# A change to a kernel

A Trainium2 kernel in raw Bass. Each change is traced through the code before it is run; then its result is given, and at the end why.

## The inputs

From the reference program:

~~~python
kernel_name = 'mk_macaron_d1_jaxref_r8_6ac093'
~~~

The reference program's inputs, by name, type and shape:

~~~text
L0_attn_x: float32 [1, 2048, 256]
L0_attn_ln1_w: float32 [256]
L0_attn_ln1_b: float32 [256]
L0_attn_ln2_w: float32 [256]
L0_attn_ln2_b: float32 [256]
L0_attn_time_decay: float32 [256]
L0_attn_time_first: float32 [256]
L0_attn_tmk: float32 [256]
L0_attn_tmv: float32 [256]
L0_attn_tmr: float32 [256]
L0_attn_Wk: float32 [256, 256]
L0_attn_Wv: float32 [256, 256]
L0_attn_Wr: float32 [256, 256]
L0_attn_Wo: float32 [256, 256]
L0_attn_cmk: float32 [256]
L0_attn_cmr: float32 [256]
L0_attn_Wck: float32 [1024, 256]
L0_attn_Wcv: float32 [256, 1024]
L0_attn_Wcr: float32 [256, 256]
L0_ffn_lut: float32 [16]
L0_ffn_gate_idx: int32 [688, 256]
L0_ffn_up_idx: int32 [688, 256]
L0_ffn_down_idx: int32 [256, 688]
~~~

## The kernel

This version passes the check below. Parts that the changes do not touch are left out, as marked.

~~~python
from contextlib import ExitStack
import concourse.bass as bass
from concourse import mybir
P = 128
F32 = mybir.dt.float32
F32R = mybir.dt.float32r
I32 = mybir.dt.int32
ALU = mybir.AluOpType
ACT = mybir.ActivationFunctionType
T, C, I, H = 2048, 256, 688, 1024
EPS = 1e-5
NEG_INF = -1e38
CT = 256
NC = T // CT
TT = CT // P
KC = C // P
W = TT * C
IP = 3
KI = 2 * IP
IPAD = KI * P
ILAST = I - (KI - 1) * P
KH = H // P
HP = KH // 2
HID = KH + 2
LUT = 16
PARAMS = ["ln1_w", "ln1_b", "ln2_w", "ln2_b", "time_decay", "time_first", "tmk", "tmv", "tmr", "cmk", "cmr"]
SQUARE = ["Wk", "Wv", "Wr", "Wo", "Wcr"]
LOOP0, LOOP1 = 4, NC
def need(eng, sem, value):
    if isinstance(value, int) and value <= 0:
        return
    eng.wait_ge(sem, value)
def upto(per, index, count):
    if isinstance(count, int) and count <= 0:
        return 0
    return per * (count - 1) + index + 1
def build(nc, x, params, lut, idx_gate, idx_up, idx_down, square, wck, wcv, out):
    with ExitStack() as ctx:
        def sb(name, shape, dt=F32):
            return ctx.enter_context(nc.sbuf_tensor(name, [P, *shape], dt))
        def sem(name):
            return ctx.enter_context(nc.semaphore(name))
        gu = [[ctx.enter_context(nc.psum_tensor(f"gu{i}{j}", [P, 2, CT], F32)) for j in range(2)] for i in range(2)]
        bankA = ctx.enter_context(nc.psum_tensor("bankA", [P, 2, CT], F32))
        bankB = ctx.enter_context(nc.psum_tensor("bankB", [P, 2, CT], F32))
        bankC = ctx.enter_context(nc.psum_tensor("bankC", [P, 2, CT], F32))
        bankT = ctx.enter_context(nc.psum_tensor("bankT", [P, 2, CT], F32))
# ... lines 48 to 50 left out
        w_sq = [sb(f"w_sq{s}", [len(SQUARE), KC, C], F32R) for s in ("_hi", "_lo")]
# ... lines 52 to 60 left out
        mhalf, eps, minus = sb("mhalf", [TT]), sb("eps", [TT]), sb("minus", [TT])
        x_in = sb("x_in", [TT, C])
        z03_tok = sb("z03_tok", [TT, C])
        z12_tok = sb("z12_tok", [TT, C])
        z0 = [sb(f"z0{s}", [KC, CT], F32R) for s in ("_hi", "_lo")]
# ... lines 66 to 69 left out
        EARLY = len(SQUARE) * W + KC * H + KH * C + W
        with nc.sbuf_tensor("early", [P, EARLY], F32) as early:
            pass
        mix = [sb(f"mix{s}", [3, KC, CT], F32R) for s in ("_hi", "_lo")]
        cmix = [sb(f"cmix{s}", [2, KC, CT], F32R) for s in ("_hi", "_lo")]
        att = [sb(f"att{s}", [KC, CT], F32R) for s in ("_hi", "_lo")]
        z3 = [sb(f"z3{s}", [KC, CT], F32R) for s in ("_hi", "_lo")]
        st6 = sb("st6", [4, TT, 6])
        mv = sb("mv", [4, TT, 2])
        veps = sb("veps", [4, TT])
        rstd = sb("rstd", [4, TT])
        nbias = sb("nbias", [4, TT])
        nmean = sb("nmean", [4, TT])
        veps2, scale2, shift2 = (sb(n, [2, TT]) for n in ("veps2", "scale2", "shift2"))
        DECODE = 2 * KC * I + KI * C + 2 * 8 * W
        region = sb("region", [DECODE])
        at = [0]
        def take(*shape):
            n = 1
            for s in shape:
                n *= s
            v = region[:, at[0]:at[0] + n]
            at[0] += n
            if len(shape) == 2:
                v = v.rearrange("p (a b) -> p a b", a=shape[0])
            if len(shape) == 3:
                v = v.rearrange("p (a b c) -> p a b c", a=shape[0], b=shape[1])
            return v
# ... lines 98 to 111 left out
        er = take(KC, CT)
        kv_m = take(KC, CT)
        n1 = take(KC, CT)
        n2 = take(KC, CT)
# ... lines 116 to 119 left out
        th = take(TT, C)
# ... lines 121 to 129 left out
        s_x, s_out = sem("s_x"), sem("s_out")
        g_ident, g_clear, g_leaf, g_wlo = (sem(f"g_{n}") for n in ("ident", "clear", "leaf", "wlo"))
        v_init, v_clear, v_lutd, v_bit, v_mask, v_sel, v_raw = (sem(f"v_{n}") for n in ("init", "clear", "lutd", "bit", "mask", "sel", "raw"))
# ... lines 133 to 138 left out
        a_zh = {k: sem(f"a_zh{k}") for k in (0, 3)}
        v_zl = {k: sem(f"v_zl{k}") for k in (0, 3)}
        p_t = [sem(f"p_t{k}") for k in range(4)]
        p_gu, a_sil, v_h, a_hh, g_hl = ([sem(f"{n}{s}") for s in "AC"] for n in ("p_gu", "a_sil", "v_h", "a_hh", "g_hl"))
        p_dn = [sem(f"p_dn{s}") for s in "AC"]
        v_x1, v_out = sem("v_x1"), sem("v_out")
        a_cy1, a_xn1, v_dx1 = sem("a_cy1"), sem("a_xn1"), sem("v_dx1")
        v_xm, a_xmh, v_xml = sem("v_xm"), sem("a_xmh"), sem("v_xml")
        p_k, p_v, p_r = sem("p_k"), sem("p_v"), sem("p_r")
        v_cyw, v_pp, v_ng, a_er, a_re, a_ex = (sem(n) for n in ("v_cyw", "v_pp", "v_ng", "a_er", "a_re", "a_ex"))
        v_m, v_ab, v_n1, v_n2, g_d1, v_n, g_dn, v_de, v_rc, v_at, v_atl = (
            sem(n) for n in ("v_m", "v_ab", "v_n1", "v_n2", "g_d1", "v_n", "g_dn", "v_de", "v_rc", "v_at", "v_atl"))
        a_ath = sem("a_ath")
        p_wo, v_x2 = sem("p_wo"), sem("v_x2")
        a_cy2, a_xn2, v_dx2 = sem("a_cy2"), sem("a_xn2"), sem("v_dx2")
        v_cm, a_cmh, v_cml = sem("v_cm"), sem("a_cmh"), sem("v_cml")
        p_cr, a_th = sem("p_cr"), sem("a_th")
        p_ck, a_rl, v_h2, a_h2h, g_h2l = (sem(n) for n in ("p_ck", "a_rl", "v_h2", "a_h2h", "g_h2l"))
        p_cv, v_t3, v_x3 = sem("p_cv"), sem("v_t3"), sem("v_x3")
        def pcol(name, k):
            return par[:, PARAMS.index(name), k:k + 1]
        def flat(t):
            return t[:].rearrange("p a b -> p (a b)") if len(t.shape) == 3 else t
        def ck_bank(p):
            return gu[BANKS[TILES.index(("M", p))]][p % 2]
        TILES = [("M", 0), ("M", 1), ("M", 2), ("M", 3), ("A", 0), ("A", 1), ("A", 2), ("C", 0), ("C", 1), ("C", 2)]
        BANKS = [0, 0, 1, 1, 0, 1, 0, 1, 0, 1]
        SLOTS = [i % 2 for i in range(len(TILES))]
        PLACES = [1, 2, 3, 4, 0, 1, 2, 3, 4, 0]
        LAG = {"A": 0, "M": 2, "C": 2}
        def hid_at(stage, k):
            return 2 * PLACES[TILES.index((stage, k // 2))] + k % 2
        def hid_pair(tile):
            q = 2 * PLACES[TILES.index(tile)]
            return slice(q, q + 2)
        def last_user(slot_of, tile, it):
            i = TILES.index(tile)
            for back, js in ((0, range(i - 1, -1, -1)), (1, range(len(TILES) - 1, -1, -1))):
                for j in js:
                    c = it - back - LAG[TILES[j][0]]
                    there = 0 <= c < NC if isinstance(c, int) else True
                    if slot_of[j] == slot_of[i] and there:
                        return TILES[j], c
            return None
        product_of = {"A": v_h[0], "C": v_h[1], "M": v_h2}
        lo_of = {"A": g_hl[0], "C": g_hl[1], "M": g_h2l}
        def wait_slot(eng, slot_of, tile, it, sem_of):
            before = last_user(slot_of, tile, it)
            if before is not None:
                (stage, p), c = before
                need(eng, sem_of[stage], upto(HP if stage == "M" else IP, p, c + 1))
# ... lines 190 to 197 left out
        NSL, NGU = len(slices), 2 * IP
        ACT_LEAVES = 4
# ... lines 200 to 202 left out
        NRAW = len(raws)
        def two(t, cols):
            return t[:, 0:2 * cols].rearrange("p (k c) -> p k c", k=2)
        block = ctx.enter_context(nc.Block())
        @block.sync
        def _(sp):
            sp.dma_start(lutb[:], lut).then_inc(l_lut, 16)
            def load_x(a):
                need(sp, v_x1, a)
                sp.dma_start(x_in[:], x[bass.ds(a * CT, CT), :].rearrange("(t p) c -> p t c", p=P)).then_inc(s_x, 16)
            for p in range(IP):
                c0, c1 = p * 2 * P, min((p + 1) * 2 * P, I)
# ... lines 215 to 228 left out
            def store(d):
                sp.wait_ge(v_out, d + 1)
                sp.dma_start(out[bass.ds(d * CT, CT), :].rearrange("(t p) c -> p t c", p=P), out_sb).then_inc(s_out, 16)
            for a in range(1, LOOP0):
# ... lines 233 to 241 left out
        def _(pe):
            def product(parts, lo_waits, terms):
                for half in range(2):
                    if half == 1:
                        for s, v in lo_waits:
                            pe.wait_ge(s, v)
                    for n, (o, weight, acts, stationary) in enumerate(terms):
                        for w, x in (((0, 0), (1, 0)) if half == 0 else ((0, 1),)):
                            l, m = (weight[w], acts[x]) if stationary == "weight" else (acts[x], weight[w])
                            first = half == 0 and n == 0 and w == 0 and parts[0]
                            last = half == 1 and n == len(terms) - 1 and parts[1]
                            mm = pe.matmul(o, l, m, start=first, stop=last, skip_group_check=True)
                return mm
            def feat(bank, weight, cols, acts):
                return [(bank[:, i, :], [u[:, k, c0:c0 + P] for u in weight], [h[:, k, :] for h in acts], "weight")
                        for i, c0 in enumerate(cols) for k in range(KC)]
            def tok(bank, weight, acts, tiles):
                return [(bank[:, t, :], [u[:, kw, :] for u in weight], [h[:, ka, t * P:(t + 1) * P] for h in acts], "acts")
                        for kw, ka in tiles for t in range(TT)]
            def transposes(k, c, src, free_sem, free_count):
                pe.wait_ge(a_z[k], c + 1)
                need(pe, free_sem, free_count)
                for t in range(TT):
                    for f in range(KC):
                        mm = pe.transpose(bankT[:, f, t * P:(t + 1) * P], src[:, t, f * P:(f + 1) * P], ident[:])
                mm.then_inc(p_t[k], 1)
            def kvr(b):
                for j, (bank, done, free_sem, count) in enumerate((
                        (bankA, p_k, a_th, b),
                        (bankB, p_v, v_x1, b + 1),
                        (bankC, p_r, v_out, b - 1))):
                    pe.wait_ge(a_xmh, upto(3, j, b + 1))
                    need(pe, free_sem, count)
                    product((True, True), [(v_xml, upto(3, j, b + 1))],
                            feat(bank, [w[:, j] for w in w_sq], (0, P), [h[:, j] for h in mix])).then_inc(done, 1)
            def cv(c, free_sem, count):
                pe.wait_ge(free_sem, count)
                for g in range(HP):
                    pe.wait_ge(a_h2h, upto(HP, g, c + 1))
                    mm = product((g == 0, g == HP - 1), [(g_h2l, upto(HP, g, c + 1))],
                                 tok(bankA, w_cv, hid, [(k, hid_at("M", k)) for k in (2 * g, 2 * g + 1)]))
                mm.then_inc(p_cv, 1)
            def gate_up(tile, c, it):
                s, p = "AC".index(tile[0]), tile[1]
                bank, z = gu[BANKS[TILES.index(tile)]], (z0, z3)[s]
                wait_slot(pe, BANKS, tile, it, product_of)
                for m, w in enumerate((w_gate, w_up)):
                    lo_waits = [(v_zl[(0, 3)[s]], c + 1)] if p == 0 and m == 0 else []
                    mm = product((True, True), lo_waits, feat(bank[m], w, (2 * p * P, (2 * p + 1) * P), z))
                mm.then_inc(p_gu[s], 1)
            def down(s, c, bank, pairs):
                for p in pairs:
                    pe.wait_ge(a_hh[s], upto(IP, p, c + 1))
                    mm = product((p == 0, p == IP - 1), [(g_hl[s], upto(IP, p, c + 1))],
                                 tok(bank, w_down, hid, [(k, hid_at("AC"[s], k)) for k in (2 * p, 2 * p + 1)]))
                if pairs[-1] == IP - 1:
                    mm.then_inc(p_dn[s], 1)
            def att_out(b, free_sem, count):
                pe.wait_ge(a_ath, b + 1)
                pe.wait_ge(free_sem, count)
                product((True, True), [(v_atl, b + 1)], tok(bankA, [w[:, 3] for w in w_sq], att, [(k, k) for k in range(KC)])
                        ).then_inc(p_wo, 1)
            def cr(c):
                pe.wait_ge(a_cmh, upto(2, 0, c + 1))
                pe.wait_ge(v_x2, c + 1)
                product((True, True), [(v_cml, upto(2, 0, c + 1))],
                        tok(bankA, [w[:, 4] for w in w_sq], [h[:, 0] for h in cmix], [(k, k) for k in range(KC)])
                        ).then_inc(p_cr, 1)
            def ck(c, g, it):
                if g == 0:
                    pe.wait_ge(a_cmh, upto(2, 1, c + 1))
                if g % 2 == 0:
                    wait_slot(pe, BANKS, ("M", g), it, product_of)
                product((True, True), [(v_cml, upto(2, 1, c + 1))] if g == 0 else [],
                        feat(ck_bank(g), w_ck, (2 * g * P, (2 * g + 1) * P), [h[:, 1] for h in cmix])).then_inc(p_ck, 1)
            def iteration(it, A, B, C_, D):
                a, b, c, d = it, it - 1, it - 2, it - 3
                if D:
                    pe.wait_ge(a_er, c + 1 if C_ else NC)
                    down(1, d, bankC, (0, 1))
                if B:
                    transposes(1, b, z12_tok, *((a_xn2, c + 1) if C_ else (a_xn2, 0)))
                if D:
                    down(1, d, bankC, (2,))
                if A:
                    transposes(0, a, z03_tok, a_xn1, b + 1)
                if C_:
                    cr(c)
                    for g in range(HP):
                        ck(c, g, it)
                if A:
                    if A and not B:
                        pe.wait_ge(a_whi, 2)
                        pe.wait_ge(g_wlo, 2)
                    pe.wait_ge(a_zh[0], a + 1)
                    gate_up(("A", 0), a, it)
                if B:
                    if B and not C_:
                        pe.wait_ge(v_raw, NRAW)
                    kvr(b)
                if C_:
                    cv(c, *((v_ng, b + 1) if B else (a_th, c + 1)))
                if A:
                    for p in (1, 2):
                        if A and not B:
                            pe.wait_ge(a_whi, 2 * p + 2)
                            pe.wait_ge(g_wlo, 2 * p + 2)
                        gate_up(("A", p), a, it)
                if C_:
                    transposes(3, c, z03_tok, *((v_zl[0], a + 1) if A else (a_xn1, NC) if B else (a_xn2, NC)))
                if A:
                    if B:
                        pe.wait_ge(v_n2, b + 1)
                    else:
                        pe.wait_ge(a_whi, NSL)
                        pe.wait_ge(g_wlo, NSL)
                    down(0, a, bankB, (0, 1))
                if C_:
                    pe.wait_ge(a_zh[3], c + 1)
                    gate_up(("C", 0), c, it)
                if A:
# ... lines 363 to 381 left out
        def _(act):
            def split_hi(dst, src):
                return act.copy(dst, src)
            def decode(n0, n1):
                def hi_of(n):
                    act.wait_ge(v_sel, 3 * (n + 1))
                    split_hi(slices[n][1], two(leaves[n % 2][:, 0], slices[n][3])).then_inc(a_whi, 1)
                for n in range(n0, n1):
                    cols = slices[n][3]
                    act.wait_ge(v_bit, n + 1)
                    need(act, g_wlo, n - 1)
                    for j in range(ACT_LEAVES):
                        ins = act.activation(leaves[n % 2][:, j, 0:2 * cols], bit0[n % 2][:, 0:2 * cols], ACT.Identity,
                                             bias=lutb[:, 2 * j:2 * j + 1], scale=lutd[:, j:j + 1])
                    ins.then_inc(a_leaf, 1)
                    if n > n0:
                        hi_of(n - 1)
                hi_of(n1 - 1)
            def split_raws():
                act.wait_ge(l_raw, 16 * NRAW)
                for raw, hi, _ in raws:
                    split_hi(hi, raw).then_inc(a_raw, 1)
            def normalise(k, c, dst, src, free):
                act.wait_ge(g_rs[k], c + 1)
                for s, v in free:
                    need(act, s, v)
                scale, shift = (rstd[:, k], nbias[:, k]) if k != 1 else (scale2[:, 1], shift2[:, 1])
                for t in range(TT):
                    ins = act.activation(dst[:, t, :], src[:, t, :], ACT.Identity, bias=shift[:, t:t + 1],
                                         scale=scale[:, t:t + 1])
                ins.then_inc(a_z[k], 1)
            def affine(k, c, xn, cy, done, wn, bn, free):
                for s, v in free:
                    need(act, s, v)
                act.copy(xn[:, :, 0:1], xn[:, :, CT:CT + 1]).then_inc(cy, 1)
                act.wait_ge(p_t[k], c + 1)
                act.wait_ge(cy, c + 1)
                for f in range(KC):
                    ins = act.activation(xn[:, f, 1:CT + 1], bankT[:, f, :], ACT.Identity, bias=pcol(bn, f), scale=pcol(wn, f))
                ins.then_inc(done, 1)
            def iteration(it, A, B, C_, D):
                a, b, c, d = it, it - 1, it - 2, it - 3
# ... lines 424 to 428 left out
                    normalise(1, b, z12_tok, x1, [(p_t[2], c + 1)])
                if C_:
                    mix_hi(cmix, c, 0, 2, v_cm, a_cmh, p_cr, c)
                if A:
                    normalise(0, a, z03_tok, x_in, [(p_t[3], d + 1)])
                if B:
                    affine(1, b, xn1, a_cy1, a_xn1, "ln1_w", "ln1_b", [(v_xm, upto(3, 2, b))])
                if C_:
                    mix_hi(cmix, c, 1, 2, v_cm, a_cmh, p_ck, HP * c)
                if A:
                    act.wait_ge(p_t[0], a + 1)
                    need(act, p_gu[0], upto(IP, IP - 1, a))
                    split_hi(z0[0][:], bankT[:]).then_inc(a_zh[0], 1)
                if C_:
                    act.wait_ge(p_cr, c + 1)
                    need(act, v_x3, c)
                    act.activation(th, bankA[:], ACT.Tanh, scale=0.5).then_inc(a_th, 1)
                if A and not B:
                    decode(0, NGU)
                if C_:
                    relu(c, 0, it)
                if B:
                    mix_hi(mix, b, 0, 3, v_xm, a_xmh, p_k, b)
                free = [(p_dn[0], b + 1 if B else NC), (p_dn[1], d + 1)]
                if C_:
                    relu(c, 1, it)
                    hidden_hi(("M", 0), c, free)
                if B:
                    mix_hi(mix, b, 1, 3, v_xm, a_xmh, p_v, b)
                if C_:
                    relu(c, 2, it)
                    hidden_hi(("M", 1), c, free)
                if B:
                    mix_hi(mix, b, 2, 3, v_xm, a_xmh, p_r, b)
                if C_:
                    relu(c, 3, it)
                    hidden_hi(("M", 2), c, free)
                    hidden_hi(("M", 3), c, free)
                if A:
                    silu(("A", 0), a, it)
                    hidden_hi(("A", 0), a, [(p_dn[1], d + 1)])
                if B:
                    act.wait_ge(v_ng, b + 1)
                    need(act, g_dn, b)
                    act.activation(ex[:, 0], ng, ACT.Relu, scale=-1.0)
                    act.activation(ex[:, 1], ng, ACT.Relu).then_inc(a_re, 1)
                    act.wait_ge(a_re, 2 * b + 1)
                    act.activation(ex[:, 0:2], ex[:, 0:2], ACT.Exp, scale=-1.0).then_inc(a_ex, 1)
                    for f in range(KC):
                        act.activation(ex[:, 2, f], ng[:, f], ACT.Relu, bias=upw[:, f:f + 1], scale=-1.0)
                        ins = act.activation(ex[:, 3, f], ng[:, f], ACT.Relu, bias=nupw[:, f:f + 1])
                    ins.then_inc(a_re, 1)
                    act.wait_ge(a_re, 2 * b + 2)
                    act.activation(ex[:, 2:4], ex[:, 2:4], ACT.Exp, scale=-1.0).then_inc(a_ex, 1)
                    act.wait_ge(p_r, b + 1)
                    need(act, v_de, b)
                    act.activation(flat(er), flat(bankC), ACT.Exp, scale=-1.0).then_inc(a_er, 1)
                free = [(p_cv, c + 1)] if C_ else [(p_dn[0], a)]
                if A:
                    silu(("A", 1), a, it)
                if C_:
                    normalise(3, c, z03_tok, x3, [(p_t[0], a + 1) if A else (p_t[3], c)])
                if A:
                    hidden_hi(("A", 1), a, free)
                    if A and not B:
                        decode(NGU, NSL)
                    silu(("A", 2), a, it)
                if C_:
                    act.wait_ge(p_t[3], c + 1)
                    need(act, p_gu[1], upto(IP, IP - 1, c))
                    split_hi(z3[0][:], bankT[:]).then_inc(a_zh[3], 1)
                if A:
                    hidden_hi(("A", 2), a, free)
                    if A and not B:
                        split_raws()
                if B:
                    act.wait_ge(v_at, b + 1)
                    need(act, p_wo, b)
                    split_hi(att[0][:], n1).then_inc(a_ath, 1)
                if C_:
                    silu(("C", 0), c, it)
# ... lines 510 to 513 left out
                if C_:
                    hidden_hi(("C", 1), c, free)
                    silu(("C", 2), c, it)
            def mix_hi(operand, c, j, per, ready, done, free_sem, count):
                act.wait_ge(ready, upto(per, j, c + 1))
                need(act, free_sem, count)
                split_hi(operand[0][:, j], xm3(j % 2)).then_inc(done, 1)
            def silu(tile, c, it):
                s, i = "AC".index(tile[0]), TILES.index(tile)
                act.wait_ge(p_gu[s], upto(IP, tile[1], c + 1))
                wait_slot(act, SLOTS, tile, it, product_of)
                act.activation(sil[:, SLOTS[i]], flat(gu[BANKS[i]][0]), ACT.Silu).then_inc(a_sil[s], 1)
            def relu(c, g, it):
                act.wait_ge(p_ck, upto(HP, g, c + 1))
                wait_slot(act, SLOTS, ("M", g), it, product_of)
                act.activation(sil[:, SLOTS[TILES.index(("M", g))]], flat(ck_bank(g)), ACT.Relu).then_inc(a_rl, 1)
            def hidden_hi(tile, c, free):
                stage, p = tile
                per, ready, done = {"A": (IP, v_h[0], a_hh[0]), "C": (IP, v_h[1], a_hh[1]), "M": (HP, v_h2, a_h2h)}[stage]
                act.wait_ge(ready, upto(per, p, c + 1))
                for fs, fv in free:
                    need(act, fs, fv)
                whole = hval[:, SLOTS[TILES.index(tile)]].rearrange("p (a b) -> p a b", a=2)
                split_hi(hid[0][:, hid_pair(tile)], whole).then_inc(done, 1)
            def xm3(j):
                return xm[:, j].rearrange("p (a b) -> p a b", a=2)
            act.wait_ge(l_par, 16)
            act.activation(wdec[:], par[:, PARAMS.index("time_decay"), :], ACT.Exp).then_inc(a_dec, 1)
            act.wait_ge(l_lut, 16)
            act.wait_ge(v_lutd, 1)
# ... lines 544 to 555 left out
        def _(dve):
            def lo(dst, whole, hi):
                return dve.tensor_tensor(dst, whole, hi.bitcast(F32), ALU.subtract)
            def prologue():
                dve.wait_ge(l_lut, 16)
                dve.tensor_tensor(lutd[:], lutb[:, 1:LUT:2], lutb[:, 0:LUT:2], ALU.subtract).then_inc(v_lutd, 1)
                dve.wait_ge(g_ident, 2)
            def constants():
                dve.wait_ge(a_dec, 1)
                dve.tensor_scalar(wdec[:], wdec[:], -1.0, None, ALU.mult).then_inc(v_init, 1)
                dve.wait_ge(v_init, 1)
                dve.tensor_tensor(upw[:], wdec[:], par[:, PARAMS.index("time_first"), :], ALU.add).then_inc(v_init, 1)
                dve.wait_ge(v_init, 2)
                dve.tensor_scalar(nupw[:], upw[:], -1.0, None, ALU.mult).then_inc(v_init, 1)
            def decode(n0, n1):
                def bit(n):
                    idx, _, _, cols, loaded = slices[n]
                    dve.wait_ge(loaded, 32)
                    need(dve, a_leaf, n - 1)
                    need(dve, g_leaf, n - 1)
                    dve.tensor_scalar(two(bit0[n % 2], cols), idx, 1, None, ALU.bitwise_and).then_inc(v_bit, 1)
                bit(n0)
                for n in range(n0, n1):
                    idx, _, _, cols, _ = slices[n]
                    if n + 1 < n1:
                        bit(n + 1)
                    tree = leaves[n % 2]
                    for lev in range(3):
                        m = 3 * n + lev
                        need(dve, v_sel, m)
                        dve.tensor_scalar(two(mask, cols), idx, 2 << lev, None, ALU.bitwise_and).then_inc(v_mask, 1)
                        dve.wait_ge(v_mask, m + 1)
                        if lev == 0:
                            dve.wait_ge(a_leaf, n + 1)
                            dve.wait_ge(g_leaf, n + 1)
                        st = 1 << lev
                        dve.copy_predicated(tree[:, 0:8:2 * st, 0:2 * cols],
                                            mask[:, 0:2 * cols].unsqueeze(1).to_broadcast([P, 4 >> lev, 2 * cols]),
                                            tree[:, st:8:2 * st, 0:2 * cols]).then_inc(v_sel, 1)
            def split_raws():
                for n, (raw, hi, lo_) in enumerate(raws):
                    dve.wait_ge(a_raw, n + 1)
                    lo(lo_, raw, hi).then_inc(v_raw, 1)
            def clear():
                dve.wait_ge(a_whi, NSL)
                dve.wait_ge(g_wlo, NSL)
                dve.memset(xn1[:, :, CT:CT + 1], 0.0)
                dve.memset(xn2[:, :, CT:CT + 1], 0.0)
                dve.memset(state[:, 0, :, CT:CT + 1], NEG_INF)
                dve.memset(state[:, 1:3, :, CT:CT + 1], 0.0).then_inc(v_clear, 1)
                dve.wait_ge(v_clear, 1)
            def stats(k, c, src):
                for t in range(TT):
                    ins = dve.bn_stats(st6[:, k, t, :], src[:, t, :])
                ins.then_inc(v_st[k], 1)
                dve.wait_ge(g_ident, 2)
                dve.wait_ge(v_st[k], c + 1)
                need(dve, g_rs[k], c)
                for t in range(TT):
                    ins = dve.bn_aggr(mv[:, k, t, :], st6[:, k, t, :])
                ins.then_inc(v_mv[k], 1)
            def product(tile, c, it):
                s, i = "AC".index(tile[0]), TILES.index(tile)
                dve.wait_ge(a_sil[s], upto(IP, tile[1], c + 1))
                wait_slot(dve, SLOTS, tile, it, lo_of)
                dve.tensor_tensor(hval[:, SLOTS[i]], sil[:, SLOTS[i]], flat(gu[BANKS[i]][1]), ALU.mult).then_inc(v_h[s], 1)
            def relu_square(c, g, it):
                q = SLOTS[TILES.index(("M", g))]
                dve.wait_ge(a_rl, upto(HP, g, c + 1))
                wait_slot(dve, SLOTS, ("M", g), it, lo_of)
                dve.tensor_tensor(hval[:, q], sil[:, q], flat(ck_bank(g)), ALU.mult).then_inc(v_h2, 1)
            def wkv_state(b):
                dve.tensor_copy(state[:, :, :, 0:1], state[:, :, :, CT:CT + 1]).then_inc(v_cyw, 1)
                dve.wait_ge(v_cyw, b + 1)
                dve.wait_ge(p_k, b + 1)
                for f in range(KC):
                    ins = dve.tensor_tensor_scan(state[:, 0, f, 1:CT + 1], wdec[:, f:f + 1].to_broadcast([P, CT]), bankA[:, f, :],
                                                 state[:, 0, f, 0:1], ALU.add, ALU.max)
                ins.then_inc(v_pp, 1)
                dve.wait_ge(v_pp, b + 1)
                need(dve, a_re, 2 * b)
                for f in range(KC):
                    ins = dve.scalar_tensor_tensor(ng[:, f], state[:, 0, f, 0:CT], wdec[:, f:f + 1], bankA[:, f, :],
                                                   ALU.add, ALU.subtract)
                ins.then_inc(v_ng, 1)
            def wkv_scans(b):
                dve.wait_ge(a_ex, 2 * b + 1)
                dve.wait_ge(p_v, b + 1)
                need(dve, v_at, b)
                dve.tensor_tensor(kv_m, ex[:, 1], bankB[:], ALU.mult).then_inc(v_m, 1)
                dve.wait_ge(v_m, b + 1)
                for f in range(KC):
                    for j, add in ((1, kv_m[:, f]), (2, ex[:, 1, f])):
                        ins = dve.tensor_tensor_scan(state[:, j, f, 1:CT + 1], ex[:, 0, f], add, state[:, j, f, 0:1],
                                                     ALU.mult, ALU.add)
                ins.then_inc(v_ab, 1)
            def wkv_new(b):
                dve.wait_ge(a_ex, 2 * b + 2)
                need(dve, v_atl, b)
                need(dve, a_ath, b)
                dve.tensor_tensor(n2, ex[:, 3], bankB[:], ALU.mult).then_inc(v_n2, 1)
            def wkv_sums(b):
                dve.wait_ge(v_ab, b + 1)
                dve.tensor_tensor(n1, ex[:, 2], state[:, 1, :, 0:CT], ALU.mult).then_inc(v_n1, 1)
                dve.wait_ge(v_n1, b + 1)
                dve.tensor_tensor(n1, n1, n2, ALU.add).then_inc(v_n, 1)
            def wkv_ratio(b):
                dve.wait_ge(g_dn, b + 1)
                dve.wait_ge(v_n, b + 1)
                dve.scalar_tensor_tensor(n2, er, 1.0, kv_m, ALU.add, ALU.mult).then_inc(v_de, 1)
                dve.wait_ge(v_de, b + 1)
                dve.reciprocal(kv_m, n2).then_inc(v_rc, 1)
                dve.wait_ge(v_rc, b + 1)
                dve.tensor_tensor(n1, n1, kv_m, ALU.mult).then_inc(v_at, 1)
            def mix_whole(src, j, name, free, done):
                for s, v in free:
                    need(dve, s, v)
                for f in range(KC):
                    ins = dve.scalar_tensor_tensor(xm[:, j % 2, f * CT:(f + 1) * CT], dx[:, f], pcol(name, f),
                                                   src[:, f, 0:CT], ALU.mult, ALU.add)
                ins.then_inc(done, 1)
            def mix_lo(operand, c, j, per, whole, hi, done):
                dve.wait_ge(whole, upto(per, j, c + 1))
                dve.wait_ge(hi, upto(per, j, c + 1))
                lo(operand[1][:, j], xm[:, j % 2].rearrange("p (a b) -> p a b", a=2), operand[0][:, j]).then_inc(done, 1)
            def cmix_whole(c, j):
                n = upto(3, 2 - j, c + 1)
                mix_whole(xn2, j, ("cmr", "cmk")[j], [(v_xml, n), (a_xmh, n)], v_cm)
            def tmix_whole(b, j):
                if j < 2:
                    free = [(v_cml, upto(2, j, b)), (a_cmh, upto(2, j, b))]
                else:
                    free = [(v_xml, upto(3, 0, b + 1)), (a_xmh, upto(3, 0, b + 1))]
                mix_whole(xn1, j, ("tmk", "tmv", "tmr")[j], free, v_xm)
            def iteration(it, A, B, C_, D):
                a, b, c, d = it, it - 1, it - 2, it - 3
                if D:
                    product(("C", 2), d, it - 1)
                if A:
                    dve.wait_ge(s_x, 16 * (a + 1))
                    stats(0, a, x_in)
                if C_:
                    dve.wait_ge(a_xn2, c + 1)
                    need(dve, v_xm, upto(3, 2, c + 1))
                    dve.tensor_tensor(dx, xn2[:, :, 1:CT + 1], xn2[:, :, 0:CT], ALU.subtract).then_inc(v_dx2, 1)
                    dve.wait_ge(v_dx2, c + 1)
                    cmix_whole(c, 0)
                    cmix_whole(c, 1)
                    mix_lo(cmix, c, 0, 2, v_cm, a_cmh, v_cml)
                if D:
                    dve.wait_ge(p_dn[1], d + 1)
                    need(dve, s_out, 16 * d)
                    dve.scalar_tensor_tensor(out_sb, bankC[:], 0.5, x3, ALU.mult, ALU.add).then_inc(v_out, 1)
                if A:
                    dve.wait_ge(a_zh[0], a + 1)
                    lo(z0[1][:], bankT[:], z0[0][:]).then_inc(v_zl[0], 1)
                if C_:
                    mix_lo(cmix, c, 1, 2, v_cm, a_cmh, v_cml)
                if A and not B:
                    decode(0, NGU)
                if B:
                    dve.wait_ge(a_xn1, b + 1)
                    need(dve, v_cm, upto(2, 1, b))
                    dve.tensor_tensor(dx, xn1[:, :, 1:CT + 1], xn1[:, :, 0:CT], ALU.subtract).then_inc(v_dx1, 1)
                    dve.wait_ge(v_dx1, b + 1)
                    tmix_whole(b, 0)
                if C_:
                    relu_square(c, 0, it)
                if B:
                    tmix_whole(b, 1)
                    mix_lo(mix, b, 0, 3, v_xm, a_xmh, v_xml)
                if C_:
                    relu_square(c, 1, it)
                if B:
                    mix_lo(mix, b, 1, 3, v_xm, a_xmh, v_xml)
                    tmix_whole(b, 2)
                if C_:
                    relu_square(c, 2, it)
                if B:
                    mix_lo(mix, b, 2, 3, v_xm, a_xmh, v_xml)
                if C_:
                    relu_square(c, 3, it)
                if A:
                    product(("A", 0), a, it)
                if B:
                    wkv_state(b)
                    wkv_scans(b)
                if C_:
                    dve.wait_ge(p_cv, c + 1)
                    dve.scalar_tensor_tensor(th, th, 1.0, bankA[:], ALU.add, ALU.mult).then_inc(v_t3, 1)
                    dve.wait_ge(v_t3, c + 1)
                    dve.wait_ge(g_x12, c + 1)
                    need(dve, v_out, d + 1)
                    dve.scalar_tensor_tensor(x3, th, 0.5, x12, ALU.mult, ALU.add).then_inc(v_x3, 1)
                    dve.wait_ge(v_x3, c + 1)
                    stats(3, c, x3)
                if B:
                    wkv_new(b)
                if A:
                    product(("A", 1), a, it)
                    if A and not B:
                        decode(NGU, NSL)
                if B:
                    wkv_sums(b)
                if A:
                    product(("A", 2), a, it)
                    if A and not B:
                        split_raws()
                if C_:
                    dve.wait_ge(a_zh[3], c + 1)
                    lo(z3[1][:], bankT[:], z3[0][:]).then_inc(v_zl[3], 1)
                if B:
                    wkv_ratio(b)
                    dve.wait_ge(a_ath, b + 1)
                    lo(att[1][:], n1, att[0][:]).then_inc(v_atl, 1)
                if A:
                    dve.wait_ge(p_dn[0], a + 1)
                    need(dve, g_x1k, b + 1)
                    need(dve, a_z[1], b + 1)
                    dve.scalar_tensor_tensor(x1[:], bankB[:], 0.5, x_in[:], ALU.mult, ALU.add).then_inc(v_x1, 1)
                    dve.wait_ge(v_x1, a + 1)
                    stats(1, a, x1)
                if C_:
                    product(("C", 0), c, it)
                if B:
                    dve.wait_ge(p_wo, b + 1)
                    dve.wait_ge(g_y, b + 1)
                    need(dve, g_x12, c + 1)
                    dve.tensor_tensor(x2, bankA[:], y, ALU.add).then_inc(v_x2, 1)
                    dve.wait_ge(v_x2, b + 1)
                    stats(2, b, x2)
# ... lines 787 to 801 left out
        def _(pool):
            def rsqrt(k, c):
                pool.wait_ge(v_mv[k], c + 1)
                need(pool, a_z[k], c)
                pool.tensor_tensor(veps[:, k], mv[:, k, :, 1], eps[:], ALU.add).then_inc(g_ve[k], 1)
                pool.tensor_tensor(nmean[:, k], mv[:, k, :, 0], minus[:], ALU.mult).then_inc(g_mr[k], 1)
                pool.wait_ge(g_ve[k], c + 1)
                pool.tensor_tensor(rstd[:, k], veps[:, k], mhalf[:], ALU.pow).then_inc(g_pw[k], 1)
                pool.wait_ge(g_pw[k], c + 1)
                pool.wait_ge(g_mr[k], c + 1)
                pool.tensor_tensor(nbias[:, k], nmean[:, k], rstd[:, k], ALU.mult).then_inc(g_rs[k], 1)
            def rsqrt_double(c):
                var, mean = mv[:, 1, :, 1], mv[:, 1, :, 0]
                pool.wait_ge(v_mv[1], c + 1)
                need(pool, a_z[1], c)
                need(pool, g_y, c)
                pool.tensor_tensor(veps2[:, 0], var, eps[:], ALU.add).then_inc(g_ve[1], 1)
                pool.tensor_tensor(nmean[:, 1], mean, minus[:], ALU.mult).then_inc(g_mr[1], 1)
                pool.wait_ge(g_ve[1], 3 * c + 1)
                pool.tensor_tensor(veps2[:, 1], veps2[:, 0], eps[:], ALU.mult).then_inc(g_ve[1], 1)
                pool.wait_ge(g_ve[1], 3 * c + 2)
                pool.tensor_tensor(veps2[:, 1], veps2[:, 1], var, ALU.add).then_inc(g_ve[1], 1)
                pool.wait_ge(g_ve[1], 3 * c + 3)
                pool.tensor_tensor(scale2[:], veps2[:], mhalf[:].unsqueeze(1).to_broadcast([P, 2, TT]), ALU.pow).then_inc(g_pw[1], 1)
                pool.wait_ge(g_pw[1], c + 1)
                pool.wait_ge(g_mr[1], c + 1)
                pool.tensor_tensor(shift2[:], scale2[:], nmean[:, 1:2].to_broadcast([P, 2, TT]), ALU.mult).then_inc(g_rs[1], 1)
            def hidden_lo(tile, c):
                stage, p = tile
                per, ready, done = {"A": (IP, a_hh[0], g_hl[0]), "C": (IP, a_hh[1], g_hl[1]), "M": (HP, a_h2h, g_h2l)}[stage]
                pool.wait_ge(ready, upto(per, p, c + 1))
                whole = hval[:, SLOTS[TILES.index(tile)]].rearrange("p (a b) -> p a b", a=2)
                pool.tensor_tensor(hid[1][:, hid_pair(tile)], whole, hid[0][:, hid_pair(tile)].bitcast(F32),
                                   ALU.subtract).then_inc(done, 1)
            def decode(n0, n1):
                def lo_of_slice(n):
                    _, hi, lo_, cols, _ = slices[n]
                    pool.wait_ge(a_whi, n + 1)
                    pool.tensor_tensor(lo_, two(leaves[n % 2][:, 0], cols), hi.bitcast(F32), ALU.subtract).then_inc(g_wlo, 1)
                for n in range(n0, n1):
                    cols = slices[n][3]
                    pool.wait_ge(v_bit, n + 1)
                    need(pool, a_whi, n - 1)
                    for j in range(ACT_LEAVES, 8):
                        ins = pool.tensor_scalar(leaves[n % 2][:, j, 0:2 * cols], bit0[n % 2][:, 0:2 * cols],
                                                 lutd[:, j:j + 1], lutb[:, 2 * j:2 * j + 1], ALU.mult, ALU.add)
                    ins.then_inc(g_leaf, 1)
                    if n > n0:
                        lo_of_slice(n - 1)
                lo_of_slice(n1 - 1)
            def iteration(it, A, B, C_, D):
                a, b, c, d = it, it - 1, it - 2, it - 3
                if D:
                    hidden_lo(("C", 2), d)
                if A:
                    rsqrt(0, a)
                    if A and not B:
                        decode(0, NGU)
                if C_:
                    for g in range(HP):
                        hidden_lo(("M", g), c)
                if A:
                    hidden_lo(("A", 0), a)
                if C_:
                    pool.wait_ge(v_x2, c + 1)
                    need(pool, v_x3, c)
                    pool.tensor_tensor(x12, x2, x1k, ALU.add).then_inc(g_x12, 1)
                if B:
                    before = c + 1 if isinstance(it, int) else pool.snap(c + 1)
                    pool.wait_ge(g_ident, 2)
                    need(pool, g_x12, before)
                    pool.tensor_scalar(x1k, x1[:], 1.0, 0.0, ALU.mult, ALU.add).then_inc(g_x1k, 1)
                    pool.wait_ge(g_ident, 2)
                    need(pool, v_x2, before)
                    for t in range(TT):
                        ins = pool.tensor_scalar(y[:, t], x1[:, t], scale2[:, 0, t:t + 1], shift2[:, 0, t:t + 1],
                                                 ALU.mult, ALU.add)
                    ins.then_inc(g_y, 1)
                    pool.wait_ge(v_ab, b + 1)
                    pool.wait_ge(a_ex, 2 * b + 2)
                    pool.tensor_tensor(kv_m, ex[:, 2], state[:, 2, :, 0:CT], ALU.mult).then_inc(g_d1, 1)
                    pool.wait_ge(g_d1, b + 1)
                    pool.tensor_tensor(kv_m, kv_m, ex[:, 3], ALU.add).then_inc(g_dn, 1)
                if C_:
                    rsqrt(3, c)
                if A:
                    hidden_lo(("A", 1), a)
                    if A and not B:
                        decode(NGU, NSL)
                    hidden_lo(("A", 2), a)
                if C_:
                    hidden_lo(("C", 0), c)
                if B:
                    rsqrt(2, b)
                if A:
                    rsqrt_double(a)
                if C_:
                    hidden_lo(("C", 1), c)
# ... lines 900 to 922 left out
def kernel(**inputs):
# ... lines 924 to 926 left out
    def tiles(w):
        r, c = w.shape
        return np.ascontiguousarray(w.reshape(r // P, P, c).transpose(1, 0, 2))
    def get(name):
        return np.asarray(inputs["L0_" + name])
# ... lines 932 to 944 left out
    args = [nc.dram_tensor(n, a.shape, mybir.dt.from_np(a.dtype), kind="ExternalInput").ap() for n, a in arrays.items()]
    out = nc.dram_tensor("out", (T, C), F32, kind="ExternalOutput").ap()
# ... lines 947 to 950 left out
~~~

## The check

Each version is built for the chip and then run in the instruction-level simulator with its race detector on. The run must end, and the outputs must be finite and agree with the reference within bounds. A version can fail by a data race, a semaphore race, a deadlock, NaN or inf, wrong values, a read of memory that it has not written, or a refusal by the build. The simulator fills memory that was never written with NaN and refuses most reads of bytes that still belong to an earlier tile. The race detector takes semaphore waits and drains, with what follows from them, as order. Queue order serves between TensorE's matmuls and transposes, except in the row-tile case below; on another engine it does not order a compute instruction's write after an earlier compute instruction's read, whatever the distance. It also counts as data races, when nothing orders them, two engines on one PSUM bank and 32-partition quadrant, reads included; two matmuls from different row tiles of one tiling mode into one bank and quadrant; and two Pool instructions in which different Q7 cores both read or both write the same 16 partitions, the cores being counted from each operand's start partition. A wait on an engine's compute instruction covers its earlier compute instructions. Most reads of SBUF or PSUM bytes last written under another tensor's name are refused, padding included.

## Change 1, to the kernel above

~~~diff
--- before.py
+++ after.py
@@ -79,6 +79,7 @@
         veps = sb("veps", [4, TT])
         rstd = sb("rstd", [4, TT])
         nbias = sb("nbias", [4, TT])
+        warm = sb("warm", [TT])
         nmean = sb("nmean", [4, TT])
         veps2, scale2, shift2 = (sb(n, [2, TT]) for n in ("veps2", "scale2", "shift2"))
         DECODE = 2 * KC * I + KI * C + 2 * 8 * W
@@ -265,15 +266,15 @@
                     for f in range(KC):
                         mm = pe.transpose(bankT[:, f, t * P:(t + 1) * P], src[:, t, f * P:(f + 1) * P], ident[:])
                 mm.then_inc(p_t[k], 1)
-            def kvr(b):
-                for j, (bank, done, free_sem, count) in enumerate((
-                        (bankA, p_k, a_th, b),
-                        (bankB, p_v, v_x1, b + 1),
-                        (bankC, p_r, v_out, b - 1))):
-                    pe.wait_ge(a_xmh, upto(3, j, b + 1))
-                    need(pe, free_sem, count)
-                    product((True, True), [(v_xml, upto(3, j, b + 1))],
-                            feat(bank, [w[:, j] for w in w_sq], (0, P), [h[:, j] for h in mix])).then_inc(done, 1)
+            def time_mix(b, j):
+                bank, done, free_sem, count = (
+                    (bankA, p_k, a_th, b),
+                    (bankB, p_v, v_x1, b + 1),
+                    (bankC, p_r, v_out, b - 1))[j]
+                pe.wait_ge(a_xmh, upto(3, j, b + 1))
+                need(pe, free_sem, count)
+                product((True, True), [(v_xml, upto(3, j, b + 1))],
+                        feat(bank, [w[:, j] for w in w_sq], (0, P), [h[:, j] for h in mix])).then_inc(done, 1)
             def cv(c, free_sem, count):
                 pe.wait_ge(free_sem, count)
                 for g in range(HP):
@@ -319,16 +320,23 @@
                 if D:
                     pe.wait_ge(a_er, c + 1 if C_ else NC)
                     down(1, d, bankC, (0, 1))
-                if B:
-                    transposes(1, b, z12_tok, *((a_xn2, c + 1) if C_ else (a_xn2, 0)))
                 if D:
                     down(1, d, bankC, (2,))
+                if B:
+                    transposes(1, b, z12_tok, a_xn2, c + 1)
+                if C_:
+                    cr(c)
+                    ck(c, 0, it)
+                    ck(c, 1, it)
                 if A:
                     transposes(0, a, z03_tok, a_xn1, b + 1)
                 if C_:
-                    cr(c)
-                    for g in range(HP):
-                        ck(c, g, it)
+                    ck(c, 2, it)
+                    ck(c, 3, it)
+                if B:
+                    if B and not C_:
+                        pe.wait_ge(v_raw, NRAW)
+                    time_mix(b, 0)
                 if A:
                     if A and not B:
                         pe.wait_ge(a_whi, 2)
@@ -336,9 +344,8 @@
                     pe.wait_ge(a_zh[0], a + 1)
                     gate_up(("A", 0), a, it)
                 if B:
-                    if B and not C_:
-                        pe.wait_ge(v_raw, NRAW)
-                    kvr(b)
+                    time_mix(b, 1)
+                    time_mix(b, 2)
                 if C_:
                     cv(c, *((v_ng, b + 1) if B else (a_th, c + 1)))
                 if A:
@@ -435,24 +442,24 @@
                     affine(1, b, xn1, a_cy1, a_xn1, "ln1_w", "ln1_b", [(v_xm, upto(3, 2, b))])
                 if C_:
                     mix_hi(cmix, c, 1, 2, v_cm, a_cmh, p_ck, HP * c)
+                if C_:
+                    act.wait_ge(p_cr, c + 1)
+                    need(act, v_x3, c)
+                    act.activation(th, bankA[:], ACT.Tanh, scale=0.5).then_inc(a_th, 1)
+                if C_:
+                    relu(c, 0, it)
+                if B:
+                    mix_hi(mix, b, 0, 3, v_xm, a_xmh, p_k, b)
+                free = [(p_dn[0], b + 1 if B else NC), (p_dn[1], d + 1)]
+                if C_:
+                    relu(c, 1, it)
+                    hidden_hi(("M", 0), c, free)
                 if A:
                     act.wait_ge(p_t[0], a + 1)
                     need(act, p_gu[0], upto(IP, IP - 1, a))
                     split_hi(z0[0][:], bankT[:]).then_inc(a_zh[0], 1)
-                if C_:
-                    act.wait_ge(p_cr, c + 1)
-                    need(act, v_x3, c)
-                    act.activation(th, bankA[:], ACT.Tanh, scale=0.5).then_inc(a_th, 1)
                 if A and not B:
                     decode(0, NGU)
-                if C_:
-                    relu(c, 0, it)
-                if B:
-                    mix_hi(mix, b, 0, 3, v_xm, a_xmh, p_k, b)
-                free = [(p_dn[0], b + 1 if B else NC), (p_dn[1], d + 1)]
-                if C_:
-                    relu(c, 1, it)
-                    hidden_hi(("M", 0), c, free)
                 if B:
                     mix_hi(mix, b, 1, 3, v_xm, a_xmh, p_v, b)
                 if C_:
@@ -464,10 +471,8 @@
                     relu(c, 3, it)
                     hidden_hi(("M", 2), c, free)
                     hidden_hi(("M", 3), c, free)
-                if A:
-                    silu(("A", 0), a, it)
-                    hidden_hi(("A", 0), a, [(p_dn[1], d + 1)])
-                if B:
+                if B:
+                    act.activation(warm[:], mhalf[:], ACT.Exp)
                     act.wait_ge(v_ng, b + 1)
                     need(act, g_dn, b)
                     act.activation(ex[:, 0], ng, ACT.Relu, scale=-1.0)
@@ -485,6 +490,8 @@
                     act.activation(flat(er), flat(bankC), ACT.Exp, scale=-1.0).then_inc(a_er, 1)
                 free = [(p_cv, c + 1)] if C_ else [(p_dn[0], a)]
                 if A:
+                    silu(("A", 0), a, it)
+                    hidden_hi(("A", 0), a, [(p_dn[1], d + 1)])
                     silu(("A", 1), a, it)
                 if C_:
                     normalise(3, c, z03_tok, x3, [(p_t[0], a + 1) if A else (p_t[3], c)])
@@ -659,13 +666,16 @@
                 dve.tensor_tensor(n1, ex[:, 2], state[:, 1, :, 0:CT], ALU.mult).then_inc(v_n1, 1)
                 dve.wait_ge(v_n1, b + 1)
                 dve.tensor_tensor(n1, n1, n2, ALU.add).then_inc(v_n, 1)
+            def wkv_sigmoid(b):
+                dve.wait_ge(v_n, b + 1)
+                dve.wait_ge(g_dn, b + 1)
+                dve.wait_ge(a_er, b + 1)
+                dve.scalar_tensor_tensor(n2, er, 1.0, kv_m, ALU.add, ALU.mult).then_inc(v_de, 1)
+            def wkv_reciprocal(b, f):
+                dve.wait_ge(v_de, b + 1)
+                dve.reciprocal(kv_m[:, f], n2[:, f]).then_inc(v_rc, 1)
             def wkv_ratio(b):
-                dve.wait_ge(g_dn, b + 1)
-                dve.wait_ge(v_n, b + 1)
-                dve.scalar_tensor_tensor(n2, er, 1.0, kv_m, ALU.add, ALU.mult).then_inc(v_de, 1)
-                dve.wait_ge(v_de, b + 1)
-                dve.reciprocal(kv_m, n2).then_inc(v_rc, 1)
-                dve.wait_ge(v_rc, b + 1)
+                dve.wait_ge(v_rc, KC * (b + 1))
                 dve.tensor_tensor(n1, n1, kv_m, ALU.mult).then_inc(v_at, 1)
             def mix_whole(src, j, name, free, done):
                 for s, v in free:
@@ -691,9 +701,6 @@
                 a, b, c, d = it, it - 1, it - 2, it - 3
                 if D:
                     product(("C", 2), d, it - 1)
-                if A:
-                    dve.wait_ge(s_x, 16 * (a + 1))
-                    stats(0, a, x_in)
                 if C_:
                     dve.wait_ge(a_xn2, c + 1)
                     need(dve, v_xm, upto(3, 2, c + 1))
@@ -702,17 +709,15 @@
                     cmix_whole(c, 0)
                     cmix_whole(c, 1)
                     mix_lo(cmix, c, 0, 2, v_cm, a_cmh, v_cml)
+                if A:
+                    dve.wait_ge(s_x, 16 * (a + 1))
+                    stats(0, a, x_in)
                 if D:
                     dve.wait_ge(p_dn[1], d + 1)
                     need(dve, s_out, 16 * d)
                     dve.scalar_tensor_tensor(out_sb, bankC[:], 0.5, x3, ALU.mult, ALU.add).then_inc(v_out, 1)
-                if A:
-                    dve.wait_ge(a_zh[0], a + 1)
-                    lo(z0[1][:], bankT[:], z0[0][:]).then_inc(v_zl[0], 1)
                 if C_:
                     mix_lo(cmix, c, 1, 2, v_cm, a_cmh, v_cml)
-                if A and not B:
-                    decode(0, NGU)
                 if B:
                     dve.wait_ge(a_xn1, b + 1)
                     need(dve, v_cm, upto(2, 1, b))
@@ -726,6 +731,11 @@
                     mix_lo(mix, b, 0, 3, v_xm, a_xmh, v_xml)
                 if C_:
                     relu_square(c, 1, it)
+                if A:
+                    dve.wait_ge(a_zh[0], a + 1)
+                    lo(z0[1][:], bankT[:], z0[0][:]).then_inc(v_zl[0], 1)
+                if A and not B:
+                    decode(0, NGU)
                 if B:
                     mix_lo(mix, b, 1, 3, v_xm, a_xmh, v_xml)
                     tmix_whole(b, 2)
@@ -735,11 +745,15 @@
                     mix_lo(mix, b, 2, 3, v_xm, a_xmh, v_xml)
                 if C_:
                     relu_square(c, 3, it)
-                if A:
-                    product(("A", 0), a, it)
                 if B:
                     wkv_state(b)
                     wkv_scans(b)
+                    wkv_new(b)
+                    wkv_sums(b)
+                if A:
+                    product(("A", 0), a, it)
+                if B:
+                    wkv_sigmoid(b)
                 if C_:
                     dve.wait_ge(p_cv, c + 1)
                     dve.scalar_tensor_tensor(th, th, 1.0, bankA[:], ALU.add, ALU.mult).then_inc(v_t3, 1)
@@ -749,22 +763,21 @@
                     dve.scalar_tensor_tensor(x3, th, 0.5, x12, ALU.mult, ALU.add).then_inc(v_x3, 1)
                     dve.wait_ge(v_x3, c + 1)
                     stats(3, c, x3)
-                if B:
-                    wkv_new(b)
                 if A:
                     product(("A", 1), a, it)
-                    if A and not B:
-                        decode(NGU, NSL)
-                if B:
-                    wkv_sums(b)
+                if A and not B:
+                    decode(NGU, NSL)
+                if B:
+                    wkv_reciprocal(b, 0)
                 if A:
                     product(("A", 2), a, it)
-                    if A and not B:
-                        split_raws()
+                if A and not B:
+                    split_raws()
                 if C_:
                     dve.wait_ge(a_zh[3], c + 1)
                     lo(z3[1][:], bankT[:], z3[0][:]).then_inc(v_zl[3], 1)
                 if B:
+                    wkv_reciprocal(b, 1)
                     wkv_ratio(b)
                     dve.wait_ge(a_ath, b + 1)
                     lo(att[1][:], n1, att[0][:]).then_inc(v_atl, 1)
@@ -860,8 +873,6 @@
                 if C_:
                     for g in range(HP):
                         hidden_lo(("M", g), c)
-                if A:
-                    hidden_lo(("A", 0), a)
                 if C_:
                     pool.wait_ge(v_x2, c + 1)
                     need(pool, v_x3, c)
@@ -882,12 +893,15 @@
                     pool.tensor_tensor(kv_m, ex[:, 2], state[:, 2, :, 0:CT], ALU.mult).then_inc(g_d1, 1)
                     pool.wait_ge(g_d1, b + 1)
                     pool.tensor_tensor(kv_m, kv_m, ex[:, 3], ALU.add).then_inc(g_dn, 1)
+                if A:
+                    hidden_lo(("A", 0), a)
                 if C_:
                     rsqrt(3, c)
                 if A:
                     hidden_lo(("A", 1), a)
-                    if A and not B:
-                        decode(NGU, NSL)
+                if A and not B:
+                    decode(NGU, NSL)
+                if A:
                     hidden_lo(("A", 2), a)
                 if C_:
                     hidden_lo(("C", 0), c)
~~~

### Trace

1. The hunks in order.
   - Buffers: new SBUF tensor `warm` of [P, 2].
   - PE: `kvr` becomes `time_mix(b, j)` with the same banks, waits and counts. `down(1, d, bankC, (2,))` moves before `transposes(1, ...)`, whose free count becomes `c + 1` always. `cr`, `ck` 0 and `ck` 1 move before `transposes(0, ...)`, with `ck` 2 and 3 after it. `time_mix` 0 comes before `gate_up(("A", 0))`, and 1 and 2 after.
   - ACT: tanh, relu 0, mix_hi 0, relu 1 and hidden_hi M0 move before the z0 split. An Exp into `warm` is added. silu and hidden_hi of A0 move after `er`.
   - DVE: `wkv_ratio` is split into `wkv_sigmoid`, `wkv_reciprocal` per f and the last multiply. `stats(0)`, the z0 low part, decode, `wkv_new`, `wkv_sums` and product A0 move.
   - Pool: `hidden_lo(("A", 0))` moves after the B block.

2. Allocation of `warm`. Does it shift something that must lie over `early`? EARLY = 5·512 + 2·1024 + 8·256 + 512 = 7168 words. What follows `early` is mix 3072 + cmix 2048 + att 1024 + z3 1024 = 7168. So st6 and later lie past it, and `warm` sits among them. Growth is tiny; the total cannot be formed.

3. Use of `warm`. `act.activation(warm[:], mhalf[:], ACT.Exp)` reads mhalf, whose write is in an omitted line. ACT has by then waited `g_rs[1]` ≥ b+1 in `normalise(1, ...)`. That value follows Pool's `pow` with the same mhalf, so whoever writes it is ordered before. The values are finite, and nothing reads `warm`. The next trip's write follows `act.wait_ge(a_re, 2 * b + 1)`, a wait on a later ACT instruction that covers this one.

4. bankT. Sequence per trip: transposes 1, 0, 3, then the last ones (omitted). `transposes(1, b, z12_tok, a_xn2, c + 1)`: at it=1, c+1 = 0 and `need` skips, as the old `(a_xn2, 0)` did. Is the it=0 reader of bankT finished? `gate_up(("A", 0))` at it=0 waited `v_zl[0]` ≥ 1 on PE, so yes. `transposes(0)` waits a_xn1 b+1, the end of the affine read. `transposes(3)` waits v_zl[0] a+1, and DVE's `lo` itself waits a_zh[0], so both z0 readers are done.

5. bankA. `cr` waits v_x2 c+1. `time_mix` 0 waits `a_th` ≥ b = c+1, the tanh read of the same trip. ACT issues that tanh before z0 hi and needs only p_cr and v_x3 c. `cv` waits v_ng b+1, after both DVE reads of k. No read is left uncovered. bankB: `time_mix` 1 keeps v_x1 b+1, and `down(0, ...)` waits v_n2 b+1. The kv_m product reads bankB earlier on DVE, so that wait covers it. bankC: v_out b-1 = d+1, and `down(1)` waits a_er c+1.

6. gu banks. BANKS give A0 the pair of M0/M1. `wait_slot` for A0 finds M1 (index 1), waiting v_h2 upto(4,1,c+1). At it=5, c=3 that is 4·3+2 = 14, incremented by relu_square 1. A2 waits A0's v_h[0]. The PE order of tiles is still M0..M3, A0, A1, A2, so the helper still matches.

7. Deadlock, first half of a middle trip (it=5, a=5, b=4, c=3, d=2). Could moved `stats(0)` block itself? DVE first needs a_cmh 0 for `mix_lo(cmix, 0)`. ACT issues that mix_hi before `normalise(0)`, so the chain DVE→Pool rsqrt 0→ACT normalise 0 has no cycle. PE `down` with p=2 waits g_hl of C2. Pool's first item is that hidden_lo, fed by DVE's first product. Then affine 1 follows transposes 1, cmix 1 hi/lo frees ck 0, and relu 0 runs. mix_hi 0 needs tmix_whole 0, which precedes relu_square 0 on DVE. hidden_hi M0 needs relu_square 0 and p_dn counts of d or earlier, met by PE's start.

8. Does z0 now close a ring? ACT z0 hi waits p_t[0]: PE reaches it after ck 1, needing a_xn1 and a_z[0], both earlier on ACT. DVE's z0 low follows relu_square 1, whose relu 1 precedes z0 hi. Its hval slot 1 waits C2's low, Pool's first item. mix_lo 1 then waits mix_hi 1, which ACT issues after z0 hi. PE ck 2 comes before relu 2. gate_up A0 needs v_zl[0] and M1's product; both exist by then. No ring.

9. Second half. ACT after hidden_hi M3 waits v_ng 5. DVE gives it after relu_square 3 and p_k 5. `wkv_scans` waits a_ex 9 and p_v 5; PE reaches `time_mix` 1 after gate_up A0. `wkv_new` waits a_ex 10, which ACT reaches without DVE in between. `er` waits p_r 5 and v_de 4. Only then silu A0, for which product A0 on DVE now waits after wkv_sums. `wkv_sigmoid` waits g_dn 5: Pool gets there with v_ab and a_ex and no wait on A0, since hidden_lo A0 was moved behind it. Left in its old place, that hidden_lo would have waited on a_hh[0]; DVE's scans no longer wait on A0 anyway.

10. Further: cv needs v_ng and Pool's M lows; p_cv releases x3 and stats 3. Pool's rsqrt 3 follows hidden_lo A0, fed by hidden_hi A0, which needs product A0, already issued. silu A1 precedes normalise 3 on ACT, and stats 3 precedes product A1 on DVE, so neither waits on the other backwards. Product A2 needs A0's low (slot 0), which is available. att needs v_at after product A2, and hidden_hi A2 precedes it on ACT. Clear.

11. Data order in the wkv parts. n2 is written by `wkv_new`; where is its read by `n1 + n2` ordered? Between them stands `dve.wait_ge(v_n1, b + 1)`, a wait on a later DVE instruction, covering v_n2's. n1's old readers (ACT split, DVE lo) are waited in wkv_new by v_atl b and a_ath b. `wkv_sigmoid` overwrites n2 after v_n, and reads kv_m after g_dn and er after the new a_er wait. Pool's writes of kv_m follow v_ab, after the scans' reads.

12. Reciprocal: kv_m[:, f] is written after v_de b+1, which covers the read of kv_m. v_rc rises by 2 per trip; `KC * (b + 1)` with KC = 2 gives 2 at b=0, 10 at b=4 and 16 at b=7. One engine increments it. The next trip's kv_m write waits v_at b.

13. ex: ACT's first Relu over ex follows v_ng b+1, after the previous trip's DVE reads, and g_dn b, after Pool's. The state carry copy: DVE waited g_dn in sigmoid, so Pool's read of state[:, 2] is finished.

14. End trips. it=0: `normalise` 0, z0 hi, decode(0, 6) on ACT; z0 low then decode on DVE; rsqrt 0 then decode on Pool. gate_up A1 and A2 need a_whi 4 and 6, both from that decode. silu A0, hidden_hi A0, silu A1, hidden_hi A1 on ACT, then decode(NGU, NSL) on all three: Pool takes A0, A1, decode. it=1: v_raw NRAW comes from it=0, and PE waits it before `time_mix` 0, the first use. it=8 (A false): z0 and A's gate_up drop out and transposes 3 uses (a_xn1, NC), met. it=9: cv waits a_th c+1.

15. hid place 0: hidden_lo A0 follows hidden_hi A0, which waited p_dn[1] d+1, so C2's old rows are read. The left-out ACT lines at the iteration's start and the PE tail are unchanged and not judged.

16. No fault was found. The riskiest accesses are n2 read soon after its write, closed by `dve.wait_ge(v_n1, b + 1)`, and er read by DVE, closed by `dve.wait_ge(a_er, b + 1)`. The order of the four queues has no cycle in the first, middle or last trips. The forecast is a pass.

Verdict before the run: it passes the check (chance of passing: 86 in 100).

### Result

The version passed the check.

## Why change 1 passed

A near version failed with a data race:

~~~text
RaceCondition: Single-core race (core 0)
READ(region) without proper synchronization with prior op WRITE(region) which is Activation instruction #446, but this READ is only synchronized with Activation instructions through #445.
Prior Instruction I-3127 : ACT Activation wait:S[v_de]>=7 out=[dt.float32@region_set+6666:[[12480, 128], [1, 512]]] in=[dt.float32@bankC_set:[[512, 128], [1, 512]], 0, -1, 0] func=ActivationFunctionType.Exp  update:S[a_er]++1
[cut]
~~~

From that version to this one:

~~~diff
--- before.py
+++ after.py
@@ -670,4 +670,5 @@
                 dve.wait_ge(v_n, b + 1)
                 dve.wait_ge(g_dn, b + 1)
+                dve.wait_ge(a_er, b + 1)
                 dve.scalar_tensor_tensor(n2, er, 1.0, kv_m, ALU.add, ALU.mult).then_inc(v_de, 1)
             def wkv_reciprocal(b, f):
~~~

It could most easily have broken at the read of `er` in `wkv_sigmoid`; `dve.wait_ge(a_er, b + 1)` keeps it right.

ACT writes `er` with the Exp of `bankC` that increments `a_er`. In the old order `wkv_ratio` had no wait on `a_er`. It stood after `product(("A", 2), ...)`, whose `a_sil[0]` wait covers `er`, and after the `a_zh[3]` wait under `if C_:`.

Now `wkv_sigmoid` comes ahead of that `a_zh[3]` wait. Where A holds, `product(("A", 0), ...)` waits for a `silu` that ACT issues after `er`. At it=8, with a=8, A is false and that product drops out.

The near version lacks exactly this line. Its message names the Activation that waits `S[v_de]>=7`, reads `bankC_set` and updates `a_er`: `need(act, v_de, b)` with b=7, so it=8. It was instruction #446, and the read was synchronized only through #445, likely the second Exp on `ex`, which `dve.wait_ge(a_ex, 2 * b + 2)` covers.

The rule comes from the message and the check: a wait on an engine's compute instruction orders its compute instructions up to the awaited one, and no later one. The near version's effect on a chip was not run.

The trace in hindsight. Step 11 decided it: "er after the new a_er wait" closes the read that the near version shows racing. It did not work out that the wait is needed only where A is false, at it=8.

One false step. Step 7: "p_dn counts of d or earlier". The list holds `(p_dn[0], b + 1 if B else NC)`, which at b=4 asks for 5, chunk 4 and not d=2. That count belongs to the previous trip's `down(0, ...)`, so the conclusion stands.

Step 3's "The values are finite" rested on a left-out write of `mhalf`. Steps 4 and 15 left the unseen transposes and the PE tail open. The pass settles these for the simulator.

To carry over. When a read is moved earlier on its queue, list the waits it used to stand behind and check each trip's flags, the draining trips included: cover from an optional block's wait disappears when that block is off.
